# A change to a kernel

A Trainium2 kernel in raw Bass. Each change is traced through the code before it is run; then its result is given, and at the end why.

## The inputs

The reference program's inputs, by name, type and shape:

~~~text
x: float32 [8, 256, 256]
cond_64: float32 [8, 64]
fside_16xSxS_0: float32 [16, 256, 256]
mask_BxS_bk0: bool [8, 256]
L0_cond_wt: float32 [8, 256]
L0_cond_wg: float32 [8, 64]
L0_cond_w_gate: float32 [8, 256, 128]
L0_cond_w_up: float32 [8, 256, 128]
L0_cond_w_down: float32 [8, 128, 256]
L0_cond_sw_gate: float32 [256, 256]
L0_cond_sw_up: float32 [256, 256]
L0_cond_sw_down: float32 [256, 256]
L0_ffn_Wg: float32 [256, 8]
L0_ffn_bg: float32 [8]
L0_ffn_W1: float32 [8, 256, 512]
L0_ffn_b1: float32 [8, 512]
L0_ffn_W2: float32 [8, 512, 256]
L0_ffn_b2: float32 [8, 256]
L1_cond_g_in: float32 [256]
L1_cond_null_attn_bias: float32 [16]
L1_cond_Wq: float32 [256, 1024]
L1_cond_Wkv: float32 [256, 128]
L1_cond_Wo: float32 [1024, 256]
L1_cond_g_out: float32 [256]
L1_ffn_gate_w: float32 [16, 256]
L1_ffn_expert_bias: float32 [16]
L1_ffn_w1: float32 [16, 128, 256]
L1_ffn_b1: float32 [16, 128]
L1_ffn_w2: float32 [16, 256, 128]
L1_ffn_b2: float32 [16, 256]
L1_ffn_w3: float32 [16, 128, 256]
L1_ffn_b3: float32 [16, 128]
L1_ffn_sw1: float32 [256, 256]
L1_ffn_sb1: float32 [256]
L1_ffn_sw2: float32 [256, 256]
L1_ffn_sb2: float32 [256]
L1_ffn_sw3: float32 [256, 256]
L1_ffn_sb3: float32 [256]
~~~

## The kernel

This version passes the check below. Parts that the changes do not touch are left out, as marked.

~~~python
from contextlib import ExitStack
import concourse.bass as bass
from concourse import mybir
F32 = mybir.dt.float32
F16 = mybir.dt.float16
I32 = mybir.dt.int32
U32 = mybir.dt.uint32
U8 = mybir.dt.uint8
ALU = mybir.AluOpType
ACT = mybir.ActivationFunctionType
AX_X = mybir.AxisListType.X
P = 128
BATCH, SEQ, DIM = 8, 256, 256
TOKENS = BATCH * SEQ
TT = TOKENS // P
KD = DIM // P
PAIRS = 2 * TOKENS
RING = 4
ROWS = 8
PAIR = 2
DEEP = 3
ROWS_DEEP = 2 * PAIR * DEEP
HEADS, DH = 16, 64
QT = SEQ // P
# ... lines 25 to 33 left out
NPAIR = HEADS // 2
QUAD = 4
CHUNKS = 2
UNITS = CHUNKS * TT // QUAD
# ... lines 38 to 46 stand in the diff
    return not isinstance(s0, int) or 0 <= s0 + off < n
def wait(eng, sem, value):
    if not isinstance(value, int) or value > 0:
        eng.wait_ge(sem, value)
def steps(eng, n, body, lead, lag, first=RING, by=RING):
# ... lines 52 to 63 left out
    def __init__(self, sem, name, depth=RING, part_of=None):
# ... lines 65 to 73 left out
        self.before = list(ring.count)
# ... lines 75 to 77 left out
        self.after = list(ring.count)
class Stage:
    def __init__(self, sem, name, experts, src, loads, eps):
        self.name, self.E, self.NT, self.src, self.loads, self.eps = name, experts, slot_tiles(experts), src, loads, eps
        self.weights_loaded = sem(f"{name}_weights_loaded")
        self.zeroed = sem(f"{name}_zeroed") if name == "d" else None
        self.tok_turned = sem(f"{name}_tok_turned")
        self.tokT_ready = sem(f"{name}_tokT_ready")
# ... lines 86 to 101 left out
        self.combined = sem(f"{name}_combined")
        self.combine_step = sem(f"{name}_combine_step")
class Ffn:
    def __init__(self, sem, name, n, hw, hk, kind, st, w_in, w_out, b_in, b_out):
        self.name, self.n, self.hw, self.hk, self.kind, self.st = name, n, hw, hk, kind, st
        self.w_in, self.w_out, self.b_in, self.b_out = w_in, w_out, b_in, b_out
        self.turned = sem(f"{name}_turned")
        self.xT_ready = sem(f"{name}_xT_ready")
        self.h_mm = sem(f"{name}_h_mm")
        self.h_pre = sem(f"{name}_h_pre")
        self.h_gate = sem(f"{name}_h_gate") if kind == "leaky" else None
        self.h_ready = sem(f"{name}_h_ready")
# ... lines 114 to 116 left out
        self.y_out = sem(f"{name}_y_out")
class Shared:
    def __init__(self, sem, name, kept, per_quad, x_of, hT, parts, w_in, w_out, b_in):
        self.x_of, self.hT, self.parts, self.w_in, self.w_out, self.b_in = x_of, hT, parts, w_in, w_out, b_in
        self.kept, self.per_quad = kept, per_quad
        self.h_mm = sem(f"{name}_h_mm")
        self.part_ready = sem(f"{name}_part_ready")
        self.h_leaky = sem(f"{name}_h_leaky") if b_in is None else None
        self.h_ready = sem(f"{name}_h_ready")
        self.y_mm = sem(f"{name}_y_mm")
        self.y_out = sem(f"{name}_y_out")
# ... lines 128 to 134 stand in the diff
        self.row_f, self.ends = self.small[:, 160:192], self.small[:, 112:128]
        self.both = region[:, 3 * 256:5 * 256].rearrange("p (c n) -> p c n", c=2)
class Attention:
    def __init__(self, sem, loads):
        self.loads = loads
# ... lines 140 to 159 left out
        self.qr_ready = sem("c_qr_ready")
# ... lines 161 to 163 left out
        self.score_ready = sem("c_score_ready")
# ... lines 165 to 176 left out
def build(nc, io):
    ctx = ExitStack()
    with ctx:
        def sb(name, shape, dt=F32):
            return ctx.enter_context(nc.sbuf_tensor(name, shape, dt))
        def sem(name):
            return ctx.enter_context(nc.semaphore(name))
        def carve(region, sizes):
            at, parts = 0, []
            for n in sizes:
                parts.append(region[:, at:at + n])
                at += n
            return parts
        x2 = sb("x2", [P, TT, DIM])
        acc = sb("acc", [P, TT, DIM])
        region_ac = sb("region_ac", [P, 10784])
        region_bd = sb("region_bd", [P, 22535])
        work = sb("work", [P, 8752])
        a_gu, a_down, a_sgu, a_sdown = carve(region_ac, [4096, 2048, 1024, 512])
        a_gu = a_gu.rearrange("p (e k n) -> p e k n", e=8, k=KD)
        a_down = a_down.rearrange("p (e n) -> p e n", e=8)
        a_sgu = a_sgu.rearrange("p (k n) -> p k n", k=KD)
        a_sdown = a_sdown.rearrange("p (k n) -> p k n", k=2)
        a_xT = x2[:, :, :].rearrange("p t n -> p (t n)")
        a_wr = region_bd[:, 0:DEEP * PAIR * 2 * KD * P].rearrange("p (r n) -> p r n", r=DEEP * PAIR)
        a_hT = region_bd[:, 20480:20480 + 2 * CHUNKS * QUAD * P]
        a_parts = region_bd[:, 14400:14400 + KEPT * 2 * QUAD * P]
# ... lines 204 to 213 left out
        d_w13, d_w2, d_s13, d_s2, d_b13, d_b2, d_sb13, c_kT, _, d_wr = carve(
# ... lines 215 to 218 left out
        d_s13 = d_s13.rearrange("p (k n) -> p k n", k=KD)
        d_s2 = d_s2.rearrange("p (k n) -> p k n", k=2)
# ... lines 221 to 225 left out
        t_raw, t_key, t_tmp, t_oh, t_top, t_den, t_pos, t_dest, t_cmp, t_cnt, t_val, t_row = carve(
            d_tmp, [32, 32, 64, 64, 4, 4, 32, 8, 256, 64, 64, 64])
        t_dest = t_dest.bitcast(U32).rearrange("p (r n) -> p r n", r=2)
# ... lines 229 to 235 stand in the diff
        xr = rows[:, ROWS:ROWS + RING, :]
        sum_rows = rows[:, 0:2 * SUMMED, :].rearrange("p (t c) n -> p t c n", c=2)
        xrT = inner[:, 0:512]
        b_xT, b_hT = carve(inner, [512, 2048])
        xT, hT = carve(inner, [DEEP * PAIR * DIM, RING * PAIR * P])
        logitsT = hT.rearrange("p (r n) -> p r n", r=2)
        xT = xT.rearrange("p (r i k n) -> p r i k n", r=DEEP, i=PAIR, k=KD)
        hT = hT.rearrange("p (r i n) -> p r i n", r=RING, i=PAIR)
# ... lines 244 to 323 left out
        psX = ctx.enter_context(nc.psum_tensor("psX", [P, 512], F32))
        psH = ctx.enter_context(nc.psum_tensor("psH", [P, 2, 512], F32))
        psHT = ctx.enter_context(nc.psum_tensor("psHT", [P, 2, 512], F32))
        psS = (psH, psHT)
        route_raw, route_key, route_tmp = (psH[:, 0, a:a + 32] for a in (400, 432, 464))
        psY = ctx.enter_context(nc.psum_tensor("psY", [P, 512], F32))
        psL = ctx.enter_context(nc.psum_tensor("psL", [P, 512], F32))
        psM = ctx.enter_context(nc.psum_tensor("psM", [P, 512], F32))
        router_x = [b[:, 0:DIM].rearrange("p (k n) -> p k n", k=KD) for b in (psX, psY)]
        pair_x = [b.rearrange("p (i k n) -> p i k n", i=PAIR, k=KD) for b in (psX[:, :], psL[:, :], psHT[:, 0, :])]
        pair_h = [b.rearrange("p (i j n) -> p i j n", i=PAIR, j=2) for b in (psH[:, 0, :], psH[:, 1, :], psHT[:, 1, :])]
        pair_y = [b.rearrange("p (i n) -> p i n", i=PAIR) for b in (psY[:, :], psM[:, :])]
        ffn_x = [b[:, 0:DIM].rearrange("p (k n) -> p k n", k=KD) for b in (psX, psL)]
# ... lines 337 to 343 stand in the diff
        values_x = psX[:, SEQ:SEQ + QT * DH].rearrange("p (i n) -> p i n", i=QT)
        y0_dram = nc.dram_tensor("y0_scratch", [TOKENS, DIM], F32, kind="Internal").ap()
        d_in = nc.dram_tensor("d_rows", [16 * TOKENS, ZROW], F32, kind="Internal").ap()
# ... lines 347 to 359 left out
        def wait_dma(eng, use, s0, off):
            eng.wait_ge(use.sems[off % len(use.sems)], done_dmas(use, s0, off))
# ... lines 362 to 376 left out
        def stage(name, experts, src, loads, eps):
            s = Stage(sem, name, experts, src, 16 * loads, eps)
            s.pair_dram = nc.dram_tensor(f"{name}_pairs", [PAIRS + s.NT * P, DIM], F32, kind="Internal").ap() if name != "a" else None
# ... lines 380 to 392 left out
        A = stage("a", 8, io["x"], 4, 1e-20)
        B = stage("b", 8, y0_dram, 3, 1e-9)
        D = stage("d", 16, None, 13, 1e-10)
        fA = ffn("af", A.NT, 256, 1, "leaky", st=A,
                 w_in=lambda j, k, t: a_wr[:, t % (DEEP * PAIR), k * 2 * P + j * P:k * 2 * P + (j + 1) * P],
                 w_out=lambda j, e: one(a_down, e), b_in=None, b_out=None)
        fB = ffn("bf", B.NT, 512, 4, "gelu", st=B,
                 w_in=lambda j, k, r: b_w1[:, r, (k * 4 + j) * P:(k * 4 + j + 1) * P],
                 w_out=lambda j, e: b_w2[:, bass.ds(e, 1), j, :].rearrange("p o n -> p (o n)"),
                 b_in=lambda e: one(b_b1, e).unsqueeze(2).to_broadcast([P, 4, P]), b_out=lambda e: one(b_b2, e))
# ... lines 403 to 412 stand in the diff
        def d_x_of(k, q):
# ... lines 414 to 422 stand in the diff
        fA.tiles, fD.tiles = (lambda f: lambda p: range(PAIR * p, min(PAIR * p + PAIR, f.n)))(fA), (lambda f: lambda p: range(PAIR * p, min(PAIR * p + PAIR, f.n)))(fD)
        fA.w_ring, fA.w_of = a_wr, lambda e: a_gu[:, bass.ds(e, 1), :, :].rearrange("p o k n -> p (o k n)")
        fD.w_ring, fD.w_of = d_wr, lambda e: d_w13[:, bass.ds(e, 1), :, :].rearrange("p o k n -> p (o k n)")
        fB.w1 = Use(w1_loaded, fB.n)
        rows_loaded = RingOf((w1_loaded, 0, RING), (slots_stored, 0, RING))
        fD.loaded = Use(rows_loaded, fD.n)
        D.slots_stored = Use(rows_gathered, fD.n)
        D.gathered = Use(RingOf((rows_loaded, RING, ROWS)), TT - SUMMED)
        D.summed = Use(RingOf((rows_loaded, 0, SUMMED)), SUMMED)
# ... lines 432 to 526 left out
        def pe_shared_in(pe, sh, i):
            q, c = i // CHUNKS, i % CHUNKS
            pe.wait_ge(sh.kept, sh.per_quad * (q + 1))
            if 2 <= i < KEPT + 2:
                pe.wait_ge(sh.part_ready, sh.parts_after(i - 2))
            elif i >= KEPT + 2:
                pe.wait_ge(sh.h_ready, i - 1)
            for n, bank in enumerate((psH, psHT)):
                at = (n * CHUNKS + c) * P
                for k in range(KD):
                    last = pe.matmul(bank[:, c, :], sh.w_in[:, k, at:at + P], sh.x_of(k, q),
                                     start=(k == 0), stop=(k == KD - 1))
            last.then_inc(sh.h_mm, 1)
        def pe_shared_out(pe, sh, q):
            pe.wait_ge(sh.h_ready, CHUNKS * (q + 1))
            for i in range(QUAD):
                t = QUAD * q + i
                wait(pe, sh.y_out, t - 1)
# ... lines 545 to 548 left out
        def pe_route_and_shared(pe, st):
# ... lines 550 to 552 left out
            pe_shared_in(pe, sh, 1)
            pe_expert_row(pe, st)
# ... lines 555 to 585 stand in the diff
                for t in range(first, last):
# ... lines 587 to 589 left out
            def out(q):
                wait(pe, B.tokT_ready, turned_before[q])
# ... lines 592 to 608 left out
        def act_shared_keep(act, sh, i):
# ... lines 610 to 639 stand in the diff
                    last = nc.scalar.activation(gate_diagonal(own, c), ident[:, :], ACT.Identity, scale=gates[:, c, t:t + 1])
            last.then_inc(sh.part_ready, 1)
        def act_shared_rest_a(act, sh):
            def turned(first, last):
                for t in range(first, last):
                    act.wait_ge(B.tok_turned, t + 1)
                    wait(act, B.logits_done, t - 1)
                    nc.scalar.copy(xrT[:, t % 2, :, :], router_x[t % 2]).then_inc(B.tokT_ready, 1)
# ... lines 648 to 654 left out
        def dve_shared_kept(dve, sh, i):
# ... lines 656 to 683 stand in the diff
                wait(pe, f.xT_ready, p - DEEP + 1)
# ... lines 685 to 689 left out
            def products_in(p):
                pe.wait_ge(f.xT_ready, p + 1)
                wait(pe, f.h_ready, p - DEEP + 1)
# ... lines 693 to 869 left out
        def dve_ffn_pairs(dve, f):
# ... lines 871 to 909 left out
            def homes(p):
                for t in f.tiles(p):
                    dve.wait_ge(*rows_landed(f, 0, t))
                n, t, at = len(f.tiles(p)), PAIR * p, PAIR * p % ROWS
# ... lines 914 to 919 left out
            for p in range(f.outs + 2):
# ... lines 921 to 924 left out
                if p >= 2:
# ... lines 926 to 932 stand in the diff
            dve.wait_ge(st.route_step, st.steps)
        def dve_best_of(dve, st, first, oh, key, top, den):
            v, m, E = nc.vector, HALF, st.E
            part = slice(first, first + m)
# ... lines 937 to 948 left out
        def dve_first_choice(dve, st, first):
            v, E = nc.vector, st.E
            part = slice(first, first + HALF)
# ... lines 952 to 1179 left out
        C = Attention(sem, 16 * 5)
        first_pair = Use(tokens_stored, 1)
        C.blocks_stored = Use(RingOf((tokens_stored, 0, 2)), NPAIR * BATCH)
        C.blocks_loaded = Use(RingOf((tokens_stored, 2, 4)), NPAIR * BATCH)
# ... lines 1184 to 1219 left out
        def pe_out(pe, p, j, b):
            pe.wait_ge(C.o_ready, p + 1)
            if j == 0:
                wait(pe, C.out_raw, 2 * b)
            for i in range(QT):
                last = pe.matmul(psM[:, i * DIM:(i + 1) * DIM], c_oT[:, p % 3, i * P:(i + 1) * P], c_wo[:, j, :],
                                 start=(j == 0 and i == 0), stop=(j == NPAIR - 1), skip_group_check=True)
            last.then_inc(C.wo_mm, 1)
# ... lines 1228 to 1247 left out
        def pe_z_turn(pe, b):
            if b == BATCH - 1:
                pe.wait_ge(D.psx_read, 2 * b - 1)
            elif b == BATCH - 2:
                pe.wait_ge(D.tokT_ready, b)
            else:
                pe.wait_ge(C.v_ready, b + 3)
            pe.wait_ge(D.token_ready, 4 * b + 2)
            for i in range(QT):
                for k in range(KD):
                    last = pe.transpose(rows_x[:, k, i, :], d_stage[:, b % 2, 0, i, k * P:(k + 1) * P], ident[:, :])
            last.then_inc(D.tok_turned, 1)
        def pe_z_logits(pe, b, bank):
            pe.wait_ge(D.tokT_ready, b + 1)
            zT = acc[:, QT * b:QT * b + QT, :].rearrange("p i n -> p (i n)").rearrange("p (k i n) -> p k i n", k=KD, i=QT)
            for i in range(QT):
                for k in range(KD):
                    last = pe.matmul(bank[:, 16 * i:16 * i + 16], zT[:, k, i, :], d_gw[:, k, :], start=(k == 0), stop=(k == KD - 1))
# ... lines 1266 to 1274 stand in the diff
            hot = d_hot[:, b % 2, :]
            earlier, own = hot[:, 0:16], [hot[:, 16 + 32 * c:48 + 32 * c] for c in range(2)]
            pe.matmul(bank[:, 0:32], before16[:, :], own[0], start=True, stop=False, skip_group_check=True)
            pe.matmul(bank[:, 0:32], before16[:, :], own[1], start=False, stop=False, skip_group_check=True)
            for c in range(2):
                pe.matmul(bank[:, 16:32], ones16[:, :], own[c][:, 0:16], start=False, stop=False, skip_group_check=True)
            last = pe.matmul(bank[:, 0:32].rearrange("p (i e) -> p i e", i=QT), ones16[:, :],
                             earlier.unsqueeze(1).to_broadcast([P, QT, 16]), start=False, stop=True, skip_group_check=True)
            if b == BATCH - 1:
                pe.matmul(bank[:, 32:48], ones16[:, :], earlier, start=False, stop=False, skip_group_check=True)
                for c in range(2):
                    for i in range(QT):
                        last = pe.matmul(bank[:, 32:48], ones16[:, :], own[c][:, 16 * i:16 * i + 16], start=False, stop=(c + i == 2),
                                         skip_group_check=True)
            last.then_inc(D.prefix_done, 1)
        def pe_z_tables(pe):
            pe.wait_ge(D.dest_ready, BATCH + 1)
            for j in range(4):
                last = pe.matmul(psL[:, 48 * j:48 * j + 48], t_den[:, j:j + 1].to_broadcast([P, P]), ident[:, 0:48],
# ... lines 1294 to 1310 stand in the diff
                s = p - LAG
                if not (last and j == NPAIR - 1):
# ... lines 1313 to 1330 stand in the diff
                    pe_v_turn(pe, b + 1)
# ... lines 1332 to 1337 stand in the diff
                    pe_out(pe, s - 1, (s - 1) % NPAIR, (s - 1) // NPAIR)
# ... lines 1339 to 1341 left out
        def pe_attention(pe):
# ... lines 1343 to 1351 left out
            batches(pe, pe_batch)
# ... lines 1353 to 1361 stand in the diff
            wait(act, C.kv_mm, b - 1)
            for k in range(KD):
                nc.scalar.activation(c_xnT[:, odd, k, :], rows_x[:, k, :, :].rearrange("p i n -> p (i n)"), ACT.Identity,
                                     scale=g_in[:, k:k + 1]).then_inc(C.xnT_ready, 1)
        def act_normal_rows(act, b):
            act.wait_ge(C.in_shifted, b + 1)
            wait(act, C.xn_turned, b)
            for i in range(QT):
                nc.scalar.activation(c_xn[:, i, :], one(x2[:, :, :], 2 * b + i), ACT.Identity, scale=in_rstd[:, i:i + 1],
                                     bias=in_shift[:, i:i + 1]).then_inc(C.xn_ready, 1)
        def act_out(act, b):
            act.wait_ge(C.out_shifted, b + 1)
            for i in range(QT):
                row = one(acc[:, :, :], 2 * b + i)
                nc.scalar.activation(row, row, ACT.Identity, scale=out_rstd[:, i:i + 1], bias=out_shift[:, i:i + 1]).then_inc(C.z_step, 1)
# ... lines 1377 to 1393 left out
        def act_exp(act, p, j, o):
            act.wait_ge(C.score_ready, 2 * p + ORDER.index(o) + 1)
            wait(act, C.blocks_turned, 3 * (p - 2) + ORDER.index(o) + 1)
            for i, (a, z) in enumerate(((0, KEYS0), (KEYS0, KEYS))):
                nc.scalar.activation(c_p[:, j % 2, o, a:z], c_sc[:, o, a:z], ACT.Exp, scale=-1.0,
                                     bias=c_min[:, o, i:i + 1], accum_out=c_sum[:, j % 2, o, i:i + 1]
                                     ).then_inc(C.p_ready, 1)
        def act_load_d(act, p):
            if p < 8:
                act.dma_start(d_w2[:, 2 * p:2 * p + 2, :], io["d_w2"][:, 2 * p:2 * p + 2, :]).then_inc(D.weights_loaded, 16)
            elif p < 12:
                dst, name = ((d_s13, "d_s13"), (d_s2, "d_s2"), (d_sb13, "d_sb13"), (d_b13, "d_b13"))[p - 8]
                act.dma_start(dst, io[name]).then_inc(D.weights_loaded, 16)
        def act_load_pairs(act, b):
            wait(act, B.combined, 2 * b)
            for i in range(QT):
                act.dma_start(c_gat[:, i, :, :], pair_rows(B, 2 * b + i)).then_inc(C.pairs_loaded, 16)
        def act_zT(act, b):
# ... lines 1412 to 1438 stand in the diff
                    act_rowsT(act, b + 1, 1 - odd)
                if j == (3 if first else 2) and not last:
                    act_normal_rows(act, b + 1)
# ... lines 1442 to 1453 stand in the diff
            act_rowsT(act, 0, 0)
# ... lines 1455 to 1458 left out
            act_queries(act, 2, 2)
# ... lines 1460 to 1466 stand in the diff
                dve.wait_ge(landed, first_pair.after[0] if i == 0 else 16)
# ... lines 1468 to 1470 left out
                nc.vector.scalar_tensor_tensor(out=row, in0=c_gat[:, i, 1, :], scalar=gates[:, 1, i:i + 1], in1=row,
                                               op0=ALU.mult, op1=ALU.add).then_inc(B.combined, 1)
                dve.wait_ge(B.combined, i + 1)
                nc.vector.bn_stats(in_stats[:, i, :], row).then_inc(C.row_step, 1)
        def dve_row_stats(dve, b):
            for i in range(QT):
                nc.vector.bn_stats(in_stats[:, i, :], one(x2[:, :, :], 2 * b + i)).then_inc(C.row_step, 1)
# ... lines 1478 to 1552 left out
        in_sbuf = RouteHome(t_raw, t_key, t_tmp[:, 0:32])
# ... lines 1554 to 1558 left out
        def dve_key(dve, b, bank, home):
            dve.wait_ge(D.logits_done, b + 1)
            dve_settled(dve)
            logits = bank[:, 0:32].rearrange("p (i e) -> p i e", i=QT)
            if home is in_sbuf:
                settling(nc.vector.tensor_copy(home.raw, logits))
            nc.vector.tensor_tensor(home.key, logits, d_eb[:, :].unsqueeze(1).to_broadcast([P, QT, 16]), ALU.add).then_inc(D.psx_read, 1)
# ... lines 1566 to 1673 left out
        def dve_dispatch(dve, b, j, last):
# ... lines 1675 to 1690 stand in the diff
            for j in range(NPAIR):
# ... lines 1692 to 1710 left out
                if j == (2 if first else 1) and not last:
                    dve.wait_ge(B.combined, 2 * b + 4)
                    dve_row_stats(dve, b + 1)
# ... lines 1714 to 1720 stand in the diff
                    dve_out_moments(dve, b - 1)
                    dve_out_variances(dve, b - 1)
        def dve_attention(dve):
            dve.wait_ge(fB.y_out, B.NT)
# ... lines 1725 to 1734 left out
            nc.vector.tensor_copy(c_nullo, psM[:, 0:DIM]).then_inc(C.null_mm, 1)
# ... lines 1736 to 1739 left out
                dve_scores(dve, 0, 0, o)
# ... lines 1741 to 1753 stand in the diff
            dve_chosen(dve, BATCH - 2, in_sbuf)
            dve_dest(dve, BATCH - 2, psM)
# ... lines 1756 to 1799 left out
        def pool_out_rstd(pool, b):
            pool.wait_ge(C.out_var, b + 1)
            pool.tensor_tensor(out_rstd[:, :], out_rstd[:, :], minus_half[:, 0:QT], ALU.pow).then_inc(C.rstd_done, 1)
# ... lines 1803 to 1820 stand in the diff
                             ).then_inc(D.token_ready, 1)
        def pool_dispatch(pool, b, n):
            if n == 0:
                pool.wait_ge(D.dest_ready, b + 1)
                pool.wait_ge(D.token_ready, 4 * b + 4)
            if n == 0 and b == 0:
                pool.wait_ge(D.zeroed, 16)
            c, i = divmod(n, QT)
            pool.indirect_dma_start(out=d_in, out_offset=bass.IndirectOffsetOnAxis(ap=t_dest[:, b % 2, n:n + 1], axis=0),
                                    in_=d_stage[:, b % 2, c, i, :], in_offset=None).then_inc(D.dispatched.sems[n], 16)
        def pool_batch(pool, b, odd, first, last):
            for j in range(NPAIR):
                p = 8 * b + j
                over = (j + 2) // NPAIR
                for n, o in enumerate(ORDER):
# ... lines 1836 to 1848 left out
                    if j == 4 and n == 0:
# ... lines 1850 to 1865 stand in the diff
                pool.wait_ge(C.loaded, C.loads)
# ... lines 1867 to 1869 left out
            elif n in (2, 4):
                a = (1, KEYS0 + P)[(n - 2) // 2]
                own = c_bias[:, :, a:a + P].rearrange("p h (b k) -> p h b k", b=4)
# ... lines 1873 to 1941 left out
        first = [(a_wt, "a_wt"), (condT, "condT"), (a_wgT, "a_wgT")]
# ... lines 1943 to 2037 left out
        def _(pe):
# ... lines 2039 to 2054 left out
            pe.wait_ge(B.weights_loaded, B.loads)
            pe.wait_ge(B.routed, 2)
            pe.wait_ge(fA.y_out, fA.outs)
            pe_ffn_b(pe, fB)
            pe.wait_ge(fB.y_out, B.NT)
            pe.wait_ge(C.loaded, C.loads)
            pe_attention(pe)
# ... lines 2062 to 2070 stand in the diff
            dve.wait_ge(first_loaded, 16 * len(first))
            for b in range(BATCH):
# ... lines 2073 to 2075 left out
            nc.vector.tensor_copy(lg_g[:, :, :].rearrange("p b e -> p (b e)"), psM[:, 0:64]).then_inc(cond_step, 1)
# ... lines 2077 to 2113 left out
            dve.wait_ge(D.weights_loaded, D.loads + 32)
            dve_ffn_pairs(dve, fD)
            sh, step, v = D.shared, D.combine_step, nc.vector
# ... lines 2117 to 2123 stand in the diff
                    wait_dma(dve, D.gathered, t - u, u)
                    dve.wait_ge(sh.y_out, t + 1)
                    wait_slot_free(dve, out_stored, t - u, u)
                    weighted(D, 0, u, t, x2[:, t, :], x2[:, t, :]).then_inc(step, 1)
                    dve.wait_ge(step, t + 1)
                    weighted(D, 1, u, t, xr[:, u, :], x2[:, t, :]).then_inc(D.combined, 1)
            def shared_last(first, last):
                for t in range(first, last):
# ... lines 2132 to 2151 stand in the diff
    def rows(w):
# ... lines 2153 to 2197 left out
def kernel(**inputs):
# ... lines 2199 to 2203 left out
    for name, a in layout(inputs).items():
        arrays[f"in_{name}"] = a
        io[name] = nc.dram_tensor(f"in_{name}", a.shape, mybir.dt.from_np(a.dtype), kind="ExternalInput").ap()
    io["out"] = nc.dram_tensor("out", (TOKENS, DIM), F32, kind="ExternalOutput").ap()
# ... lines 2208 to 2210 left out
~~~

## The check

Each version is built for the chip and then run in the instruction-level simulator with its race detector on. The run must end, and the outputs must be finite and agree with the reference within bounds. A version can fail by a data race, a semaphore race, a deadlock, NaN or inf, wrong values, a read of memory that it has not written, or a refusal by the build. The simulator fills memory that was never written with NaN and refuses most reads of bytes that still belong to an earlier tile.

## Change 1, to the kernel above

~~~diff
--- before.py
+++ after.py
@@ -38,9 +38,11 @@
 KEPT = 4
 HALF = TT // 2
 ZROW = DIM + 8
-KEPT_AT = (5, 7, 9, 11)
+KEPT_AT = (4, 6, 8, 10, 12, 14, 16, 18)
 SUMMED = 4
 FIRST_ROWS = 12
+LAST_BANKS = 8
+FIRST_HALVES = 4
 def slot_tiles(experts):
     return (PAIRS - experts) // P + experts
 def live(s0, off, n):
@@ -128,7 +130,7 @@
     def parts_after(self, i):
         return 2 * min(i + 1, KEPT) + max(0, i + 1 - KEPT)
     def gated_after(self, i):
-        return self.parts_after(i) if self.b_in is None else 2 * KEPT + i + 1
+        return self.parts_after(i) if self.b_in is None else 2 * UNITS + i + 1
 class Route:
     def __init__(self, carve, region):
         self.lg, self.key, self.tmp, self.oh1, self.oh2, self.sc, self.pos, self.small = carve(region, [256] * 8)
@@ -229,7 +231,8 @@
         d_wr = d_wr.rearrange("p (r n) -> p r n", r=DEEP * PAIR)
         c_x1, c_x2a = carve(d_b2, [8 * PIECE, 8 * PIECE])
         d_b2 = d_b2.rearrange("p (e n) -> p e n", e=16)
-        d_free, d_hT, d_parts = carve(region_ac, [KD * TOKENS, 2 * CHUNKS * QUAD * P, KEPT * 2 * QUAD * P])
+        d_parts = [region_ac[:, a:a + 2 * QUAD * P].rearrange("p (n t) -> p n t", n=2)
+                   for a in (0, 1024, *range(4608, 4608 + 6 * 1024, 1024))]
         rows, inner, ys, gat = carve(work, [ROWS_DEEP * DIM, 2560, RING * DIM, 2048])
         d_rows = rows[:, 0:ROWS * ZROW].rearrange("p (r n) -> p r n", r=ROWS)
         rows = rows.rearrange("p (r n) -> p r n", r=ROWS_DEEP)
@@ -337,7 +340,7 @@
         ffn_h = [psH[:, 0, :], psH[:, 1, :], psHT[:, 0, :], psHT[:, 1, :]]
         quad_x = [b[:, 0:DIM].rearrange("p (k n) -> p k n", k=KD) for b in (psX, psY, psHT[:, 0, :], psHT[:, 1, :])]
         shared_y = [b[:, 0:DIM] for b in (psX, psY)]
-        last_y = [b[:, 0:DIM] for b in (psX, psY, psL, psM)]
+        last_y = [b[:, 0:DIM] for b in (psX, psL, psH[:, 0, :], psH[:, 1, :], psHT[:, 0, :], psHT[:, 1, :], psY, psM)]
         ffn_y = [b[:, 0:DIM] for b in (psY, psM)]
         rows_x = psX[:, :].rearrange("p (k i n) -> p k i n", k=KD, i=QT)
         keys_values_x = psX[:, 0:SEQ]
@@ -403,10 +406,6 @@
         fD = ffn("df", D.NT, 256, 1, "silu", st=D,
                  w_in=lambda j, k, t: d_wr[:, t % (DEEP * PAIR), k * 2 * P + j * P:k * 2 * P + (j + 1) * P],
                  w_out=lambda j, e: one(d_w2, e), b_in=lambda j, e: d_b13[:, j, bass.ds(e, 1)], b_out=lambda e: one(d_b2, e))
-        def shared(name, kept, per_quad, x_of, hT, parts, w_in, w_out, b_in):
-            return Shared(sem, name, kept, per_quad, x_of,
-                          hT.rearrange("p (r c t) -> p r c t", r=2, c=CHUNKS), parts.rearrange("p (r n t) -> p r n t", r=KEPT, n=2),
-                          w_in, w_out, b_in)
         a_xT = a_xT.rearrange("p (k t) -> p k t", k=KD)
         def a_x_of(k, q):
             return a_xT[:, k, q * QUAD * P:(q + 1) * QUAD * P]
@@ -414,9 +413,10 @@
             both = acc[:, QUAD * q:QUAD * q + QUAD, :].rearrange("p t n -> p (t n)")
             return both.rearrange("p (b k n) -> p b k n", b=QUAD // QT, k=KD)[:, :, k, :]
         A.rt, B.rt = rt_a, rt_b
-        A.shared = shared("as", A.tokT_ready, QUAD, a_x_of, a_hT, a_parts, a_sgu, a_sdown, None)
+        A.shared = Shared(sem, "as", A.tokT_ready, QUAD, a_x_of, a_hT.rearrange("p (r c t) -> p r c t", r=2, c=CHUNKS),
+                          a_parts.rearrange("p (r n t) -> p r n t", r=KEPT, n=2), a_sgu, a_sdown, None)
         B.shared = None
-        D.shared = shared("ds", D.tokT_ready, QUAD // QT, d_x_of, d_hT, d_parts, d_s13, d_s2, d_sb13)
+        D.shared = Shared(sem, "ds", D.tokT_ready, QUAD // QT, d_x_of, None, d_parts, d_s13, d_s2, d_sb13)
         B.token_ready, D.token_ready = A.combined, sem("d_token_ready")
         D.dispatched = Use(RingOf((rows_gathered_deep, ROWS, ROWS_DEEP)), 4 * BATCH)
         A.ffn, B.ffn, D.ffn = fA, fB, fD
@@ -555,31 +555,45 @@
             pe_shared_in(pe, sh, 2)
             pe_invert(pe, st)
             pe_shared_in(pe, sh, 3)
+        def pe_shared_half(pe, sh, k, bank, free):
+            i, n = divmod(k, 2)
+            q, c = divmod(i, CHUNKS)
+            pe.wait_ge(sh.kept, sh.per_quad * (q + 1))
+            wait(pe, sh.part_ready, free)
+            at = (n * CHUNKS + c) * P
+            for d in range(KD):
+                last = pe.matmul(bank, sh.w_in[:, d, at:at + P], sh.x_of(d, q), start=(d == 0), stop=(d == KD - 1))
+            last.then_inc(sh.h_mm, 1)
+        def shared_bank(k):
+            return psY[:, :] if k < FIRST_HALVES else (psH, psHT)[k % 2][:, (k // 2) % CHUNKS, :]
+        def pe_shared_halves(pe, first, last):
+            for k in range(first, last):
+                free = k if k < FIRST_HALVES else max(k - 2 * CHUNKS + 1, FIRST_HALVES) if k >= FIRST_HALVES + 2 * CHUNKS else 0
+                pe_shared_half(pe, D.shared, k, shared_bank(k), free)
         def gate_diagonal(own, c):
-            return D.shared.parts[:, c, 1, own * P:(own + 1) * P]
+            return D.shared.parts[c][:, 1, own * P:(own + 1) * P]
         def pe_shared_last(pe, sh, q):
-            pe.wait_ge(sh.h_ready, CHUNKS * (q + 1))
             for i in range(QUAD):
                 t = QUAD * q + i
-                if t >= RING:
-                    pe.wait_ge(sh.y_out, t - RING + 1)
+                if i == 0:
+                    pe.wait_ge(sh.h_ready, CHUNKS * (q + 1))
+                if t == LAST_BANKS - 2:
+                    pe.wait_ge(fD.y_out, fD.outs)
+                if t >= LAST_BANKS:
+                    pe.wait_ge(sh.y_out, t - LAST_BANKS + 1)
                 own = t - (TT - SUMMED)
                 for c in range(CHUNKS):
-                    last = pe.matmul(last_y[t % RING], sh.hT[:, q % 2, c, i * P:(i + 1) * P], sh.w_out[:, c, :],
+                    last = pe.matmul(last_y[t % LAST_BANKS], sh.parts[CHUNKS * q + c][:, 0, i * P:(i + 1) * P], sh.w_out[:, c, :],
                                      start=(c == 0), stop=(c == CHUNKS - 1 and own < 0))
                 if own >= 0:
                     pe.wait_ge(sh.part_ready, sh.gated_after(UNITS - 1) + 1)
                     wait_dma(pe, D.summed, 0, own)
                     for c in range(2):
-                        last = pe.matmul(last_y[t % RING], gate_diagonal(own, c), sum_rows[:, own, c, :], start=False, stop=(c == 1))
+                        last = pe.matmul(last_y[t % LAST_BANKS], gate_diagonal(own, c), sum_rows[:, own, c, :], start=False, stop=(c == 1))
                 last.then_inc(sh.y_mm, 1)
         def pe_shared_rest_d(pe, sh):
-            pe_shared_last(pe, sh, 0)
-            pe_shared_last(pe, sh, 1)
-            for i in range(KEPT, UNITS):
-                pe_shared_in(pe, sh, i)
-            pe_shared_last(pe, sh, 2)
-            pe_shared_last(pe, sh, 3)
+            for q in range(TT // QUAD):
+                pe_shared_last(pe, sh, q)
         def pe_shared_rest_a(pe, sh):
             def turns(first, last):
                 pe.wait_ge(sh.y_out, QUAD * turns_behind[first])
@@ -610,30 +624,26 @@
             c = i % CHUNKS
             act.wait_ge(sh.h_mm, i + 1)
             for n, bank in enumerate((psH, psHT)):
-                part = sh.parts[:, i, n, :]
-                if sh.b_in is None:
-                    nc.scalar.copy(part, bank[:, c, :]).then_inc(sh.part_ready, 1)
-                else:
-                    nc.scalar.activation(part, bank[:, c, :], ACT.Identity, bias=sh.b_in[:, n * CHUNKS + c:n * CHUNKS + c + 1]
-                                         ).then_inc(sh.part_ready, 1)
+                nc.scalar.copy(sh.parts[:, i, n, :], bank[:, c, :]).then_inc(sh.part_ready, 1)
+        def act_shared_halves(act, first, last):
+            sh = D.shared
+            for k in range(first, last):
+                i, n = divmod(k, 2)
+                at = n * CHUNKS + i % CHUNKS
+                act.wait_ge(sh.h_mm, k + 1)
+                nc.scalar.activation(sh.parts[i][:, n, :], shared_bank(k), ACT.Identity, bias=sh.b_in[:, at:at + 1]).then_inc(sh.part_ready, 1)
         def act_shared_silu(act, sh, i):
             if i == 0:
-                act.wait_ge(sh.part_ready, 2 * KEPT)
-            part = sh.parts[:, i, 0, :]
+                act.wait_ge(sh.part_ready, 2 * UNITS)
+            part = sh.parts[i][:, 0, :]
             nc.scalar.activation(part, part, ACT.Silu).then_inc(sh.part_ready, 1)
-        def act_shared_gate(act, sh, i):
-            c = i % CHUNKS
-            act.wait_ge(sh.h_mm, i + 1)
-            act.wait_ge(sh.h_ready, i - KEPT + 1)
-            nc.scalar.activation(sh.parts[:, i - KEPT, 0, :], psH[:, c, :], ACT.Silu, bias=sh.b_in[:, c:c + 1]).then_inc(sh.part_ready, 1)
         def act_shared_y(act, sh, q):
             for t in range(QUAD * q, QUAD * q + QUAD):
                 act.wait_ge(sh.y_mm, t + 1)
                 nc.scalar.copy(acc[:, t, :], shared_y[t % 2]).then_inc(sh.y_out, 1)
         def act_shared_rest_d(act, sh):
-            for i in range(KEPT, UNITS):
-                act_shared_gate(act, sh, i)
             act.wait_ge(D.routed, D.all_routed)
+            act.wait_ge(sh.h_ready, UNITS)
             for own in range(SUMMED):
                 for c in range(2):
                     t = TT - SUMMED + own
@@ -656,28 +666,26 @@
             q, c = i // CHUNKS, i % CHUNKS
             gate, up = sh.parts[:, i, 0, :], sh.parts[:, i, 1, :]
             dve.wait_ge(sh.part_ready, sh.gated_after(i))
-            if sh.b_in is None:
-                nc.vector.scalar_tensor_tensor(out=gate, in0=gate, scalar=0.01, in1=gate, op0=ALU.mult, op1=ALU.max
-                                               ).then_inc(sh.h_leaky, 1)
-                dve.wait_ge(sh.h_leaky, i + 1)
+            nc.vector.scalar_tensor_tensor(out=gate, in0=gate, scalar=0.01, in1=gate, op0=ALU.mult, op1=ALU.max
+                                           ).then_inc(sh.h_leaky, 1)
+            dve.wait_ge(sh.h_leaky, i + 1)
             nc.vector.tensor_tensor(sh.hT[:, q % 2, c, :], gate, up, ALU.mult).then_inc(sh.h_ready, 1)
+        def dve_shared_gated(dve, sh, i):
+            gate, up = sh.parts[i][:, 0, :], sh.parts[i][:, 1, :]
+            dve.wait_ge(sh.part_ready, sh.gated_after(i))
+            nc.vector.tensor_tensor(gate, gate, up, ALU.mult).then_inc(sh.h_ready, 1)
         def dve_shared_new(dve, sh, i):
             q, c = i // CHUNKS, i % CHUNKS
             gate, up, inner, own = psH[:, c, :], psHT[:, c, :], sh.hT[:, q % 2, c, :], sh.parts[:, i - KEPT, 0, :]
             dve.wait_ge(sh.y_mm, QUAD * (q - 1))
-            if sh.b_in is None:
-                dve.wait_ge(sh.h_ready, i - KEPT + 1)
-                dve.wait_ge(sh.h_mm, i + 1)
-                at = KEPT + 2 * (i - KEPT)
-                nc.vector.tensor_scalar(own, gate, 0.01, None, ALU.mult).then_inc(sh.h_leaky, 1)
-                dve.wait_ge(sh.h_leaky, at + 1)
-                nc.vector.tensor_tensor(own, own, gate, ALU.max).then_inc(sh.h_leaky, 1)
-                dve.wait_ge(sh.h_leaky, at + 2)
-                nc.vector.tensor_tensor(inner, own, up, ALU.mult).then_inc(sh.h_ready, 1)
-            else:
-                dve.wait_ge(sh.part_ready, sh.gated_after(i))
-                nc.vector.scalar_tensor_tensor(out=inner, in0=up, scalar=sh.b_in[:, CHUNKS + c:CHUNKS + c + 1], in1=own,
-                                               op0=ALU.add, op1=ALU.mult).then_inc(sh.h_ready, 1)
+            dve.wait_ge(sh.h_ready, i - KEPT + 1)
+            dve.wait_ge(sh.h_mm, i + 1)
+            at = KEPT + 2 * (i - KEPT)
+            nc.vector.tensor_scalar(own, gate, 0.01, None, ALU.mult).then_inc(sh.h_leaky, 1)
+            dve.wait_ge(sh.h_leaky, at + 1)
+            nc.vector.tensor_tensor(own, own, gate, ALU.max).then_inc(sh.h_leaky, 1)
+            dve.wait_ge(sh.h_leaky, at + 2)
+            nc.vector.tensor_tensor(inner, own, up, ALU.mult).then_inc(sh.h_ready, 1)
         def pe_ffn_pairs(pe, f):
             experts = Experts(pe, f)
             def turn(p):
@@ -926,7 +934,7 @@
                     results(p - 2)
                 fetch(p + 1)
                 if f.st is D and p - 1 in KEPT_AT:
-                    dve_shared_kept(dve, D.shared, KEPT_AT.index(p - 1))
+                    dve_shared_gated(dve, D.shared, KEPT_AT.index(p - 1))
         def dve_done(dve, st, ins):
             st.steps += 1
             ins.then_inc(st.route_step, 1)
@@ -1266,9 +1274,7 @@
             last.then_inc(D.logits_done, 1)
         def pe_z_counts(pe, b, bank):
             pe.wait_ge(D.onehot_ready, b + 1)
-            if b == BATCH - 3:
-                pe.wait_ge(C.score_ready, 2 * (NPAIR * BATCH - 1))
-            elif b == BATCH - 2:
+            if b == BATCH - 2:
                 pe.wait_ge(C.out_raw, TT)
             elif b == BATCH - 1:
                 pe.wait_ge(D.psx_read, 2 * b)
@@ -1294,17 +1300,19 @@
                                  start=True, stop=True)
             last.then_inc(D.prefix_done, 1)
         def pe_dispatch_end(pe):
-            sh = D.shared
-            pe.wait_ge(D.weights_loaded, D.loads)
-            pe_shared_in(pe, sh, 0)
+            pe_z_turn(pe, BATCH - 2)
+            pe_shared_halves(pe, 4, 5)
+            pe_z_logits(pe, BATCH - 2, psX)
+            pe_shared_halves(pe, 5, 6)
             pe_z_turn(pe, BATCH - 1)
+            pe_shared_halves(pe, 6, 7)
+            pe_z_logits(pe, BATCH - 1, psL)
             pe_z_counts(pe, BATCH - 2, psM)
-            pe_z_logits(pe, BATCH - 1, psL)
-            pe_shared_in(pe, sh, 1)
+            pe_shared_halves(pe, 7, 9)
             pe_z_counts(pe, BATCH - 1, psM)
-            pe_shared_in(pe, sh, 2)
+            pe_shared_halves(pe, 9, 11)
             pe_z_tables(pe)
-            pe_shared_in(pe, sh, 3)
+            pe_shared_halves(pe, 11, 16)
         def pe_batch(pe, b, odd, first, last):
             for j in range(NPAIR):
                 p = 8 * b + j
@@ -1313,18 +1321,24 @@
                     pe_scores(pe, p + 1, (j + 1) % NPAIR, b + (j + 1) // NPAIR)
                 if s >= 0:
                     pe_sum(pe, s, s % NPAIR, s // NPAIR)
+                if j == 5 and last:
+                    pe.wait_ge(D.weights_loaded, D.loads)
+                    pe.wait_ge(C.qr_ready, NPAIR * BATCH)
+                    pe_shared_halves(pe, 0, 1)
                 if j == 6:
                     pe_out(pe, 8 * b, 0, b)
-                if j == 1 and b >= 3:
+                if j == 6 and last:
+                    pe_shared_halves(pe, 1, 2)
+                if j == 7 and last:
+                    pe_shared_halves(pe, 2, 3)
+                if j == 1 and b >= 3 and not last:
                     pe_z_counts(pe, b - 3, route_key)
-                if j == 2 and b >= 2:
+                if j == (1 if last else 2) and b >= 2:
                     pe_z_turn(pe, b - 2)
-                if j == 3 and b >= 2:
+                if j == 3 and b >= 2 and not last:
                     pe_z_logits(pe, b - 2, route_raw)
-                if j == 6 and last:
+                if j == 5 and last:
                     pe_z_counts(pe, b - 2, route_key)
-                if j == 7 and last:
-                    pe_z_turn(pe, b - 1)
                 if j == 5 and not last:
                     pe_kv(pe, b + 1, 1 - odd)
                 if j == 7 and not last:
@@ -1332,6 +1346,9 @@
                 over = (j + 3) // NPAIR
                 if not (last and over):
                     pe_queries(pe, p + 3, (j + 3) % NPAIR, (odd + over) % 2, b + over)
+                if j == 1 and last:
+                    pe_z_logits(pe, b - 2, route_raw)
+                    pe_z_counts(pe, b - 3, route_key)
                 if j == 4 and not last:
                     pe_rows(pe, b + 1)
                 if s >= 1 and j != 5:
@@ -1353,9 +1370,9 @@
             pairs = NPAIR * BATCH
             for j in range(NPAIR - LAG, NPAIR):
                 pe_sum(pe, pairs - NPAIR + j, j, BATCH - 1)
+                pe_out(pe, pairs - NPAIR + j - 1, j - 1, BATCH - 1)
                 if j == NPAIR - LAG:
-                    pe_z_logits(pe, BATCH - 2, psX)
-                pe_out(pe, pairs - NPAIR + j - 1, j - 1, BATCH - 1)
+                    pe_shared_halves(pe, 3, 4)
             pe_out(pe, pairs - 1, NPAIR - 1, BATCH - 1)
         def act_rowsT(act, b, odd):
             act.wait_ge(C.xn_turned, b + 1)
@@ -1412,27 +1429,33 @@
             act.wait_ge(D.tok_turned, b + 1)
             nc.scalar.copy(acc[:, QT * b:QT * b + QT, :].rearrange("p i n -> p (i n)"), psX[:, :]).then_inc(D.tokT_ready, 1)
         def act_dispatch_end(act):
-            sh = D.shared
-            act_shared_keep(act, sh, 0)
+            act_shared_halves(act, 3, 4)
+            act_zT(act, BATCH - 2)
+            act_shared_halves(act, 4, 5)
+            act_out(act, BATCH - 1)
+            act_shared_halves(act, 5, 6)
             act_zT(act, BATCH - 1)
-            act_shared_keep(act, sh, 1)
-            act_shared_keep(act, sh, 2)
+            act_shared_halves(act, 6, 12)
             act.wait_ge(D.exp_wanted, 1)
             nc.scalar.activation(d_sel[:, :, :], d_sel[:, :, :], ACT.Sigmoid).then_inc(D.exp_done, 1)
             nc.scalar.activation(in_mv[:, :, 0], in_mv[:, :, 0], ACT.Silu).then_inc(D.exp_done, 1)
-            act_shared_keep(act, sh, 3)
+            act_shared_halves(act, 12, 16)
         def act_batch(act, b, odd, first, last):
             for j in range(NPAIR):
                 p = 8 * b + j
                 more = not (last and j == NPAIR - 1)
                 if more:
                     act_exp(act, p + 1, j + 1, ORDER[0])
-                if j == 2 and b >= 2:
+                if j == (1 if last else 2) and b >= 2:
                     act_zT(act, b - 2)
+                if j == 5 and last:
+                    act_shared_halves(act, 0, 1)
                 if not (last and j + 3 >= NPAIR):
                     act_queries(act, p + 3, j + 3)
-                if j == 7 and not first:
+                if j == 7 and not first and not last:
                     act_out(act, b - 1)
+                if j == 6 and last:
+                    act_shared_halves(act, 1, 2)
                 if more:
                     act_exp(act, p + 1, j + 1, ORDER[1])
                 if j == 4 and not last:
@@ -1442,12 +1465,13 @@
                 if j == 3 and not last:
                     act_mask(act, b + 1)
                 act_load_d(act, p)
-                if j == 4 and b + 2 < BATCH:
+                if j == 3 and b + 2 < BATCH:
                     act_load_pairs(act, b + 2)
                 if j == 5 and not last:
                     act_kv(act, b + 1)
                 if j == 7 and last:
-                    act_zT(act, b - 1)
+                    act_shared_halves(act, 2, 3)
+                    act_out(act, b - 1)
         def act_attention(act):
             nc.scalar.activation(a_wgT[:, :], a_wgT[:, :], ACT.Exp)
             act_normal_rows(act, 0)
@@ -1460,7 +1484,6 @@
             for o in ORDER:
                 act_exp(act, 0, 0, o)
             batches(act, act_batch)
-            act_out(act, BATCH - 1)
         def dve_first_batch(dve):
             for i, landed in enumerate((first_pair.sems[0], C.pairs_loaded)):
                 row = x2[:, i, :]
@@ -1675,16 +1698,16 @@
             if j == 1 and b >= 3:
                 dve_dest(dve, b - 3, route_key)
                 dve_counted(dve, b - 3)
-            if j == 3 and b >= 2:
+            if j == (1 if last else 3) and b >= 2:
                 dve_key(dve, b - 2, route_raw, in_psum)
                 dve_best(dve, b - 2, 0, in_psum)
-            if j == 5 and b >= 2:
+            if j == (3 if last else 5) and b >= 2:
                 dve_onehot(dve, b - 2, 0, in_psum)
                 dve_best(dve, b - 2, 1, in_psum)
-            if j == (5 if last else 7) and b >= 2:
+            if j == (3 if last else 7) and b >= 2:
                 dve_onehot(dve, b - 2, 1, in_psum)
                 dve_chosen(dve, b - 2, in_psum)
-            if j == 7 and last:
+            if j == 5 and last:
                 dve_dest(dve, b - 2, route_key)
                 dve_counted(dve, b - 2)
         def dve_batch(dve, b, odd, first, last):
@@ -1714,7 +1737,7 @@
                     dve.wait_ge(C.row_step, 4 * b + 6)
                     dve_row_moments(dve, b + 1)
                     dve_row_variances(dve, b + 1)
-                if j == 5 and not first:
+                if j == (7 if last else 5) and not first:
                     dve.wait_ge(C.out_raw, 2 * b)
                     dve_out_stats(dve, b - 1)
                     dve.wait_ge(C.out_step, 4 * b - 2)
@@ -1741,13 +1764,13 @@
             batches(dve, dve_batch)
             for j in range(NPAIR - LAG, NPAIR):
                 dve_o(dve, NPAIR * (BATCH - 1) + j, j)
-            dve_key(dve, BATCH - 2, psX, in_sbuf)
             dve_out_raw(dve, BATCH - 1)
             dve.wait_ge(C.out_raw, 2 * BATCH)
             dve_out_stats(dve, BATCH - 1)
             dve.wait_ge(C.out_step, 4 * BATCH - 2)
             dve_out_moments(dve, BATCH - 1)
             dve_out_variances(dve, BATCH - 1)
+            dve_key(dve, BATCH - 2, psX, in_sbuf)
             for c in range(2):
                 dve_best(dve, BATCH - 2, c, in_sbuf)
                 dve_onehot(dve, BATCH - 2, c, in_sbuf)
@@ -1803,18 +1826,19 @@
             pool.tensor_scalar(out_shift[:, :], out_mv[:, :, 0:1].rearrange("p i o -> p (i o)"), -1.0, None, ALU.mult).then_inc(C.rstd_done, 1)
             pool_deviated(pool)
             pool.tensor_tensor(out_shift[:, :], out_shift[:, :], out_rstd[:, :], ALU.mult).then_inc(C.out_shifted, 1)
+        def pool_stage_free(pool, b, c):
+            for n in range(QT * c, QT * c + QT if b >= 2 else 0):
+                wait_dma(pool, D.dispatched, 4 * (b - 2), n)
         def pool_z(pool, b):
             if b == 0:
                 pool.wait_ge(D.zeroed, 16)
-            if b >= 2:
-                for n in range(QT):
-                    wait_dma(pool, D.dispatched, 4 * (b - 2), n)
+            if b != BATCH - 2:
+                pool_stage_free(pool, b, 0)
             for i in range(QT):
                 pool.tensor_tensor(d_stage[:, b % 2, 0, i, 0:DIM], acc[:, 2 * b + i, :], g_out[:, :], ALU.mult).then_inc(D.token_ready, 1)
         def pool_z_again(pool, b):
-            if b >= 2:
-                for n in range(QT, 2 * QT):
-                    wait_dma(pool, D.dispatched, 4 * (b - 2), n)
+            if b != BATCH - 2:
+                pool_stage_free(pool, b, 1)
             pool.wait_ge(D.token_ready, 4 * b + 2)
             pool.tensor_copy(d_stage[:, b % 2, 1, :, 0:DIM], d_stage[:, b % 2, 0, :, 0:DIM]).then_inc(D.token_ready, 1)
             pool.tensor_copy(d_stage[:, b % 2, :, :, DIM:DIM + 1].rearrange("p c i o -> p c (i o)"), id_d[:, :, 2 * b:2 * b + 2]
@@ -1850,16 +1874,17 @@
                         pool_add_bias(pool, b)
                     if j in (4, 5) and b >= 3:
                         pool_dispatch(pool, b - 3, 2 * (j - 4) + n)
-                    if j == 6 and n == 1 and not first:
+                    if j == 6 and n == 1 and last:
+                        pool_stage_free(pool, b - 1, 0)
+                        pool_stage_free(pool, b - 1, 1)
+                        for m in range(2 * QT):
+                            pool_dispatch(pool, b - 2, m)
+                    if (j, n) == ((7, 0) if last else (6, 1)) and not first:
                         pool_out_rstd(pool, b - 1)
                     if j == 7 and n == 1 and not first:
                         pool.wait_ge(C.z_step, 2 * b)
                         pool_z(pool, b - 1)
-                    if j == 7 and n == 1 and not first:
                         pool_z_again(pool, b - 1)
-                    if j == 7 and n == 1 and last:
-                        for m in range(2 * QT):
-                            pool_dispatch(pool, b - 2, m)
         def pool_biases(pool, t):
             n = t - RING - 20
             if n == 0:
@@ -2062,9 +2087,8 @@
             pe_dispatch_end(pe)
             pe.wait_ge(D.routed, 2)
             pe.wait_ge(D.weights_loaded, D.loads + 32)
-            pe.wait_ge(D.shared.part_ready, D.shared.parts_after(KEPT - 1))
+            pe.wait_ge(D.shared.part_ready, 2 * UNITS)
             pe_ffn_pairs(pe, fD)
-            pe.wait_ge(fD.y_out, fD.outs)
             pe_shared_rest_d(pe, D.shared)
         @block.vector
         def _(dve):
@@ -2117,7 +2141,7 @@
             def with_shared(first, last):
                 for t in range(first, last):
                     dve.wait_ge(sh.y_mm, t + 1)
-                    v.tensor_tensor(x2[:, t, :], x2[:, t, :], last_y[t % RING], ALU.add).then_inc(sh.y_out, 1)
+                    v.tensor_tensor(x2[:, t, :], x2[:, t, :], last_y[t % LAST_BANKS], ALU.add).then_inc(sh.y_out, 1)
             def results_last(first, last):
                 for t in range(first, last):
                     u = t % RING
@@ -2132,20 +2156,10 @@
                     u = t % RING
                     dve.wait_ge(sh.y_mm, t + 1)
                     wait_slot_free(dve, out_stored, t - u, u)
-                    v.tensor_tensor(xr[:, u, :], x2[:, t, :], last_y[u], ALU.add).then_inc(D.combined, 1)
+                    v.tensor_tensor(xr[:, u, :], x2[:, t, :], last_y[t % LAST_BANKS], ALU.add).then_inc(D.combined, 1)
             dve.wait_ge(C.x_biased, TT)
-            with_shared(0, 8)
-            dve_shared_new(dve, sh, 4)
-            results_last(0, 2)
-            dve_shared_new(dve, sh, 5)
-            results_last(2, 5)
-            dve_shared_new(dve, sh, 6)
-            results_last(5, 8)
-            dve_shared_new(dve, sh, 7)
-            with_shared(8, 10)
-            results_last(8, 10)
-            with_shared(10, 12)
-            results_last(10, 12)
+            with_shared(0, TT - SUMMED)
+            results_last(0, TT - SUMMED)
             shared_last(12, 16)
 def layout(inputs):
     import numpy as np
~~~

### Trace

1. Hunks in order.
 - Constants: `KEPT_AT` grows to 8 entries; `LAST_BANKS = 8` and `FIRST_HALVES = 4` are new. `gated_after` now uses `2 * UNITS`.
 - `d_parts` becomes eight 1024-column slices of `region_ac`. `last_y` has eight PSUM banks. D's `hT` becomes None.
 - Shared-expert input for D is split into 16 halves with `h_mm`/`part_ready`. Silu and gating are in place in `parts[i]`, and `pe_shared_last` uses eight banks.
 - `dve_shared_new` and `dve_shared_kept` lose their D branches. `dve_shared_gated` is added.
 - Last attention batch: batch 5's z turn, logits and counts move earlier, the `score_ready` wait is dropped, halves 0-3 go to psY, and out statistics for batch 6 move to j=7.
 - Pool: `pool_stage_free` is split out and dispatch(5) is moved. `act_load_pairs` moves from j=4 to j=3.
 - Ending: the `fD.y_out` wait moves to t=6, and the DVE tail is flattened.

2. Space. UNITS = 2*16//4 = 8. The slices start at 0, 1024, 4608, 5632, 6656, 7680, 8704 and 9728. The last ends at 10752, inside the 10784 columns of `region_ac`, and none overlap. Columns 2048 to 4608 are avoided. The attention names over columns 0-2047 and above 4608 are in left-out lines, so their lifetime cannot be checked here.

3. Half banks. k=0..3 use psY with `wait(pe, sh.part_ready, free)`, free = k, so each waits for ACT's read of the previous half. k=4..7 use psH0, psHT0, psH1, psHT1 with free 0. k=8 waits max(8-4+1, 4) = 5, which is half 4's read; k=15 waits 12, half 11's read. The ring is exact.

4. Is psY free at half 0? The new line `pe.wait_ge(C.qr_ready, NPAIR * BATCH)` waits for 64. ACT's last `act_queries` is for pair 63 at j=4, before its own half 0 at j=5, and PE issues no queries after j=4. The count per pair is in left-out lines; one per pair fits. `kept` needs tokT_ready 2, long passed.

5. Do halves 4-7 overwrite live scores or routing in psH? PE comes from `pe_z_turn(pe, BATCH - 2)`, which waits token_ready 26. Pool raises 25 and 26 in `pool_z(6)` at j=7, n=1. On Pool that follows `pool_dispatch(5, ...)`, which waits dest_ready 6, and `pool_out_rstd(6)`, which waits out_var 7. DVE raises out_var at j=7, after its j=5 `dve_dest` on route_key and its `dve_counted`. The Trainium skill's PSUM page calls the VectorE queue strict FIFO, so routing reads precede half 4. Score reads precede the exponentials that the final sums consume.

6. The dropped wait `C.score_ready, 2 * (NPAIR * BATCH - 1)`. Counts(5) moves from PE j=6 to j=5, just after scores for pair 62. The older slots at j=1 and j=3 also follow an even pair's scores without that wait. There DVE consumes the product in `dve_dispatch` at the same j. The new j=5 has the same form: `dve_dest(dve, b - 2, route_key)` runs at DVE j=5. The position of `dve_dispatch` among `dve_scores` calls is left out, so this closes only by form.

7. The j=1 cluster of the last batch: could it cycle? PE turns z(5), issues queries(60), then logits(5), then counts(4). Logits wait for tokT_ready 6, from ACT's `act_zT` after `act_exp(58, ORDER[0])`. That exponential needs the first score of pair 58 on DVE, while `dve_dest(4)` waits for counts(4). A cycle would need DVE to dispatch before its first score half. ACT splits its work between ORDER[0] and ORDER[1], and passing slots already place zT between them; the DVE order is not printed. DVE reads the counts in `dve_dest`, which then waits on `D.psx_read` for that read, before `dve_key` writes route_key.

8. End sequence for deadlock. ACT: half 3, zT(6), 4, out(7), 5, zT(7), 6..11, sigmoid, 12..15. PE: half 3, z_turn(6), 4, logits(6), 5, z_turn(7), 6, logits(7), counts(6), 7, 8, counts(7), 9, 10, tables, 11..15. z_turn(7) needs psx_read 13, and DVE's `dve_key(6)` needs logits(6), issued earlier. token_ready 30 needs out(7), which does not need half 5. Half 11 now precedes the sigmoid on ACT but follows `pe_z_tables`, which waits dest_ready 9. If dest_ready 9 needed exp_done there would be a cycle; that code is left out, and destinations need counts rather than sigmoid values.

9. `part_ready` totals. 16 from halves, 8 silus to 24, one diagonal to 25. `gated_after(7)` = 24, and PE waits 25 for diagonals. The silu's caller is left out; were it fixed to KEPT there would be a hang, while indexing by `KEPT_AT` supplies eight. DVE runs p up to outs+1. NT = 4080//128+16 = 47, thus about 24 pairs, so p-1 = 18 is reached.

10. Diagonals overwrite `parts[0..1][:, 1]`, the up halves. `act.wait_ge(sh.h_ready, UNITS)` orders that after all eight DVE gatings.

11. `last_y` without the early fD wait. t=0..5 use psX, psL, psH and psHT: FFN input and hidden banks, whose reads are behind `xT_ready` and `h_ready` waits. t=6 reaches psY and waits for all of fD's `y_out`. t=8 waits y_out 1, t=15 waits 8; `with_shared` supplies 12. The banks match on both sides by `t % LAST_BANKS`.

12. Pool. `pool_stage_free(6, 0/1)` waits for dispatch(4) to land before dispatch(5) increments the same semaphores. `pool_z(6)` may then skip its waits. `pool_z(7)` waits for dispatch(5), since it rewrites the odd slot. The full DMA counts are awaited.

13. `act_load_pairs` at j=3 still waits B.combined 2b+4, the same total that DVE awaits by j=1 or 2, so `c_gat` is consumed.

14. Weighing. No printed line yields a certain fault; the bank, slot and semaphore totals agree. The riskiest access is half 4 into psH bank 0, closed by `pe.wait_ge(D.token_ready, 4 * b + 2)` behind Pool's waits. The remaining exposure is a hang through unseen order in steps 7-9 or a region overlap in step 2. The forecast is a pass.

Verdict before the run: it passes the check (chance of passing: 66 in 100).

### Result

The version passed the check. It also gave the right result on a Trainium2 chip.

## Why change 1 passed

A near version failed with a semaphore race:

~~~text
SemaphoreRace: Pool (I-5290) waits for semaphore $126 rows_gathered8 >= 128, which can be met by Pool (I-5253) (incremented it to 128) and also by Pool (I-5273) (incremented it to 144): on hardware the wait may pass after either.
~~~

From that version to this one:

~~~diff
--- before.py
+++ after.py
@@ -1827,16 +1827,17 @@
             pool_deviated(pool)
             pool.tensor_tensor(out_shift[:, :], out_shift[:, :], out_rstd[:, :], ALU.mult).then_inc(C.out_shifted, 1)
+        def pool_stage_free(pool, b, c):
+            for n in range(QT * c, QT * c + QT if b >= 2 else 0):
+                wait_dma(pool, D.dispatched, 4 * (b - 2), n)
         def pool_z(pool, b):
             if b == 0:
                 pool.wait_ge(D.zeroed, 16)
-            if b >= 2:
-                for n in range(QT):
-                    wait_dma(pool, D.dispatched, 4 * (b - 2), n)
+            if b != BATCH - 2:
+                pool_stage_free(pool, b, 0)
             for i in range(QT):
                 pool.tensor_tensor(d_stage[:, b % 2, 0, i, 0:DIM], acc[:, 2 * b + i, :], g_out[:, :], ALU.mult).then_inc(D.token_ready, 1)
         def pool_z_again(pool, b):
-            if b >= 2:
-                for n in range(QT, 2 * QT):
-                    wait_dma(pool, D.dispatched, 4 * (b - 2), n)
+            if b != BATCH - 2:
+                pool_stage_free(pool, b, 1)
             pool.wait_ge(D.token_ready, 4 * b + 2)
             pool.tensor_copy(d_stage[:, b % 2, 1, :, 0:DIM], d_stage[:, b % 2, 0, :, 0:DIM]).then_inc(D.token_ready, 1)
@@ -1875,4 +1876,6 @@
                         pool_dispatch(pool, b - 3, 2 * (j - 4) + n)
                     if j == 6 and n == 1 and last:
+                        pool_stage_free(pool, b - 1, 0)
+                        pool_stage_free(pool, b - 1, 1)
                         for m in range(2 * QT):
                             pool_dispatch(pool, b - 2, m)
~~~

The near version breaks in Pool's last batch. The scatter of batch 5 now runs at `if j == 6 and n == 1 and last:`, ahead of `pool_z(pool, b - 1)` at j=7. `pool_z` of batch 6 reuses slot `b % 2` = 0, so it needs batch 4's scatters finished. Each batch adds 16 to each of the four `D.dispatched` semaphores.

In the near version `pool_z` waited inside itself, after batch 5's scatters had been issued on those semaphores. The message fits: the wait for 128 can be met by the increment to 128 (likely batch 4's) and by the one to 144 (likely batch 5's). That rule comes from the message. The Trainium skill's DMA page gives the hardware reason: with two DMAs in flight on one semaphore, the later one's early engine completions can fill the earlier one's count.

Here `pool_stage_free(pool, b - 1, 0)` and `pool_stage_free(pool, b - 1, 1)` stand before the scatter loop, so batch 4 is awaited before any increment of batch 5. `if b != BATCH - 2:` then drops the late waits for batch 6 only. In the kernel before the change the same waits were safe because the loop that dispatches batch 5 stood after the calls of `pool_z` and `pool_z_again` for batch 6.

The trace in hindsight. The forecast was right. Step 12 decided it: it places the batch 4 waits before batch 5's increments on the same semaphores, and the near version's message confirms that this order matters. Step 14 ranked half 4 into psH as riskiest instead.

Step 3 is false in one detail: "each waits for ACT's read of the previous half". Half 0 has free = 0, and `wait` emits nothing for 0; its protection is the `C.qr_ready` wait of step 4.

Steps 2, 4, 6, 7, 8, 9 and 11 rested partly on left-out lines: region lifetimes, the queries' count, DVE order, the source of dest_ready 9, the silu's caller and the FFN reads. The pass settles, for the simulated run, that no hang, race or overlap arises there.

To carry over. When a DMA issue moves ahead of a wait on the semaphore it increments, check that its increment is still ordered after the increments which that wait counts, for instance by a wait for the earlier count placed ahead of the issue.
